# A change to a kernel

A Trainium2 kernel in raw Bass for eight cores. Each change is traced through the code before it is run; then its result is given, and at the end why.

## The inputs

From the reference program:

~~~python
kernel_name = 'mk_seq_preln_d1_jaxref_1024_f81518'
def setup_inputs(seed: int = 0):
    np.random.seed(seed)
    _w = jnp.asarray
    def _L0_attn_setup():
        import jax, jax.numpy as jnp
        import numpy as np
        EPS = 1e-08
        key = jax.random.key(seed)
        k0, k1, k2, k3 = jax.random.split(key, 4)
        B, S, D = (8, 2048, 1024)
        scale = 1.0 / np.sqrt(D)
        x = jax.random.normal(k0, (B, S, D), dtype=jnp.float32)
        Wq = jax.random.normal(k1, (D, D), dtype=jnp.float32) * scale
        Wk = jax.random.normal(k2, (D, D), dtype=jnp.float32) * scale
        Wv = jax.random.normal(k3, (D, D), dtype=jnp.float32) * scale
        return {'x': x, 'Wq': Wq, 'Wk': Wk, 'Wv': Wv}
    _L0_attn_in = _L0_attn_setup()
    def _L0_ffn_setup():
        import jax, jax.numpy as jnp
        import numpy as np
        BLOCK = 16
        _GRID = jnp.array([0.0, 0.5, 1.0, 1.5, 2.0, 3.0, 4.0, 6.0], dtype=jnp.float32)
        _MID = jnp.array([0.25, 0.75, 1.25, 1.75, 2.5, 3.5, 5.0], dtype=jnp.float32)
        def fp4_quant_dequant(x):
            shape = x.shape
            xb = x.reshape(shape[:-1] + (shape[-1] // BLOCK, BLOCK))
            scale = jnp.max(jnp.abs(xb), axis=-1, keepdims=True) / 6.0
            scale = jnp.maximum(scale, jnp.float32(1e-12))
            xn = xb / scale
            idx = jnp.searchsorted(_MID, jnp.abs(xn))
            q = _GRID[idx] * jnp.sign(xn) * scale
            return q.reshape(shape)
        def fp4_linear(x, w):
            xq = fp4_quant_dequant(x)
            wq = fp4_quant_dequant(w)
            return jnp.einsum('bsk,nk->bsn', xq, wq)
        key = jax.random.key(seed)
        k1, k2, k3, k4 = jax.random.split(key, 4)
        H, I = (1024, 2816)
        x = jax.random.normal(k1, (4, 4096, H), dtype=jnp.float32)
        w_gate = jax.random.normal(k2, (I, H), dtype=jnp.float32) * 0.02
        w_up = jax.random.normal(k3, (I, H), dtype=jnp.float32) * 0.02
        w_down = jax.random.normal(k4, (H, I), dtype=jnp.float32) * 0.02
        return {'x': x, 'w_gate': w_gate, 'w_up': w_up, 'w_down': w_down}
    _L0_ffn_in = _L0_ffn_setup()
    _d = {
        "L0_attn_x": _L0_attn_in["x"],
        "L0_attn_Wq": _L0_attn_in["Wq"],
        "L0_attn_Wk": _L0_attn_in["Wk"],
        "L0_attn_Wv": _L0_attn_in["Wv"],
        "L0_ffn_w_gate": _L0_ffn_in["w_gate"],
        "L0_ffn_w_up": _L0_ffn_in["w_up"],
        "L0_ffn_w_down": _L0_ffn_in["w_down"],
    }
    _x0 = _d["L0_attn_x"]
    _d["L0_attn_x"] = jax.random.normal(jax.random.fold_in(jax.random.key(seed), 1), (32, 2048, 1024), dtype=_x0.dtype)
    del _x0
    return _d
~~~

## The kernel

This version passes the check below. Parts that the changes do not touch are left out, as marked.

~~~python
import numpy as np
import ml_dtypes
import contextlib
import concourse.bass as bass
import concourse.mybir as mybir
from concourse.bass_utils import run_bass_kernel_spmd
dt = mybir.dt
F32, F16, I16 = dt.float32, dt.float16, dt.int16
ALU = mybir.AluOpType
ACT = mybir.ActivationFunctionType
AX = mybir.AxisListType
D = 1024
DFF = 2816
NCORES = 8
_c = np.float64(np.pi) / 512.0
PI_HI = float(np.float32(_c))
PI_LO = float(np.float32(_c - np.float64(np.float32(_c))))
SCALE_UP = 16384.0
ACT_CONSTS = [1e-8]
INV_N2 = 2.0 / 1024.0
_CONST_CACHE = {}
# ... lines 22 to 37 stand in the diff
    NT = nb * (seq // 128)
    NCH = seq // 128
    rows = nb * seq
    nc = bass.Bass("TRN2", target_bir_lowering=False)
    h_x = nc.dram_tensor("x", [rows, D], F32, kind="ExternalInput").ap()
    h_wq = nc.dram_tensor("wq", [D, D], F32, kind="ExternalInput").ap()
    h_wk = nc.dram_tensor("wk", [D, D], F32, kind="ExternalInput").ap()
    h_wv = nc.dram_tensor("wv", [D, D], F32, kind="ExternalInput").ap()
# ... lines 46 to 52 stand in the diff
    h_wuT = nc.dram_tensor("wuT", [128, 8 * DFF], F16, kind="Internal").ap()
    h_wdT = nc.dram_tensor("wdT", [128, 22 * D], F16, kind="Internal").ap()
    es = contextlib.ExitStack()
    SB = lambda n, s, d=F32: es.enter_context(nc.sbuf_tensor(n, s, d))
    SEM = lambda n: es.enter_context(nc.semaphore(n))
    cpool = SB("cpool", [128, len(ACT_CONSTS)])
    for i, v in enumerate(ACT_CONSTS):
        nc.const_aps.register(F32, v, cpool[:, i:i + 1])
    u16 = SB("u16", [128, 128], F16)
    r16 = SB("r16", [128, 128], F16)
    mhalf = SB("mhalf", [128, 1])
    NXA = 6
    NQ = 2
    stats = SB("stats", [128, 12])
# ... lines 67 to 77 stand in the diff
    rs2 = [SB(f"rs2_{r}", [128, 1]) for r in range(2)]
    nm2 = [SB(f"nm2_{r}", [128, 1]) for r in range(2)]
    xbm = SB("xbm", [128, 64])
    xsd = SB("xsd", [128, 64])
    xiv = SB("xiv", [128, 64])
    hbm = SB("hbm", [128, 64])
    hsd = SB("hsd", [128, 64])
    hiv = SB("hiv", [128, 64])
    PSA = [es.enter_context(nc.psum_tensor(f"psa{i}", [128, D], F32)) for i in range(3)]
# ... lines 87 to 100 stand in the diff
        fkq = [SA(f"fkq_{r}", [128, 2, D], F16) for r in range(2)]
        qraw = [SA(f"qraw_{i}", [128, D]) for i in range(2)]
        qn = SA("qn", [128, D], F16)
        q16 = [SA(f"q16_{i}", [128, D], F16) for i in range(2)]
# ... lines 105 to 111 stand in the diff
        uu = SA("uu", [128, 2, D])
        nn = SA("nn", [128, 2, 514], F16)
        kq = [SA(f"kq_{r}", [128, 2, D], F16) for r in range(2)]
        z_s = [SA(f"z_{r}", [128, D], F16) for r in range(2)]
        zx = SA("zx", [128, D], F16)
        wx = SA("wx", [128, D], F16)
        w_s = [SA(f"w_{r}", [128, D], F16) for r in range(2)]
        wT = [SA(f"wT_{r}", [128, 8, 128], F16) for r in range(2)]
    SB2 = SB
    WuT = SB2("wuT_sb", [128, 8 * DFF], F16)
    WdT = SB2("wdT_sb", [128, 22 * D], F16)
    NX = 5
    xr = [SB2(f"xr_{i}", [128, D]) for i in range(1, NX)]
    xr = [SB2("xr_0", [128, D])] + xr
    xf = SB2("xf", [128, D])
    xn = SB2("xn", [128, D], F16)
    xq = [SB2(f"xq_{r}", [128, D], F16) for r in range(2)]
    xqT = [SB2(f"xqT_{r}", [128, 8, 128], F16) for r in range(2)]
    sil = [SB2(f"sil_{i}", [128, 512]) for i in range(3)]
    hf = [SB2(f"hf_{m}", [128, 1024]) for m in range(3)]
    hn = SB2("hn", [128, 1024], F16)
    hq = [SB2(f"hq_{m}", [128, 1024], F16) for m in range(2)]
    hqT = [SB2(f"hqT_{r}", [128, 22, 128], F16) for r in range(2)]
    JCH = [(o, min(512, DFF - o)) for o in range(0, DFF, 512)]
    SEC = [(0, 1024), (1024, 1024), (2048, 768)]
    NJ = len(JCH)
    jobs = [("u", i, 0, D) for i in range(22)] + [("g", i, 0, D) for i in range(22)]
    for i in range(8):
        for off in range(0, DFF, D):
            jobs.append(("d", i, off, min(D, DFF - off)))
    NW = len(jobs)
    h_wsrc = {"g": h_wg, "u": h_wu, "d": h_wd}
    NQST = [sum(1 for j in range(r, NW, 2) if jobs[j][0] != "g") for r in range(2)]
    NPRE = 8
    def jobs_of(i):
        if i < 0:
            return list(range(NPRE))
        return [NPRE + i] if NPRE + i < NW else []
    PRO = NT - 3
# ... lines 151 to 163 stand in the diff
    s_un, s_z, s_w, s_x2 = map(SEM, ("un", "z", "w", "x2"))
# ... lines 165 to 170 stand in the diff
    s_wd = [SEM(f"wd{m}") for m in range(3)]
    s_xr = [SEM(f"xr{i}") for i in range(NX)]
    s_bn2, s_rs2, s_xf = map(SEM, ("bn2", "rs2", "xf"))
    s_xqz = SEM("xqz")
    s_xqT = [SEM(f"xqT{r}") for r in range(2)]
    s_hqT = [[SEM(f"hqT{r}{m}") for m in range(3)] for r in range(2)]
    s_gu, s_sil, s_h, s_hqz = map(SEM, ("gu", "sil", "h", "hqz"))
    s_dn, s_res = map(SEM, ("dn", "res"))
    s_out = [SEM(f"out{i}") for i in range(NX)]
    def b3(ap):
# ... lines 181 to 186 stand in the diff
        nbk = w // 16
        v.tensor_reduce(bm[:, 0:nbk], b3(src), AX.X, ALU.max,
                        apply_absolute_value=True).then_inc(sem, 1)
        v.wait_ge(sem, base + 1)
        v.tensor_scalar(sd[:, 0:nbk], bm[:, 0:nbk], SCALE_UP / 6.0, SCALE_UP * 1e-12,
                        ALU.mult, ALU.max).then_inc(sem, 1)
        v.wait_ge(sem, base + 2)
        v.reciprocal(iv[:, 0:nbk], sd[:, 0:nbk]).then_inc(sem, 1)
        v.wait_ge(sem, base + 3)
        v.tensor_tensor(b3(dst), b3(src), bc(iv[:, 0:nbk], nbk), ALU.mult).then_inc(sem, 1)
    def quant_bits(v, n16, sem, base):
        bits = n16.bitcast(I16)
        v.wait_ge(sem, base + 4)
        v.tensor_scalar(bits, bits, 255.0, None, ALU.add).then_inc(sem, 1)
        v.wait_ge(sem, base + 5)
        v.tensor_scalar(bits, bits, -512, None, ALU.bitwise_and).then_inc(sem, 1)
    def quant_b(v, n16, sd, dst, w, sem, base):
        nbk = w // 16
        quant_bits(v, n16, sem, base)
        v.wait_ge(sem, base + 6)
        v.tensor_tensor(b3(dst), b3(n16), bc(sd[:, 0:nbk], nbk), ALU.mult).then_inc(sem, 1)
    def row(t):
        return t * 128
    def xrload(sp, t):
        if t >= NX:
            sp.wait_ge(s_out[t % NX], 16 * (t // NX))
        sp.wait_ge(s_st[t % NXA], 16 * (t // NXA + 1))
# ... lines 214 to 219 left out
    def wu_load(g):
        for j, (o, w) in enumerate(JCH):
            g.dma_start(WuT[:, 8 * o:8 * (o + w)], h_wuT[:, 8 * o:8 * (o + w)]).then_inc(s_wu[j], 16)
    def wd_load(g):
        for m, (o, w) in enumerate(SEC):
# ... lines 225 to 241 left out
            hT(t, 2)
        for i in range(NX):
            n = len(range(i, NT, NX))
            if n:
                sp.wait_ge(s_out[i], 16 * n)
    def stats2(g, t):
        r = t % 2
        g.wait_ge(s_bn2, 3 * t + 3)
        if t >= 2:
            g.wait_ge(s_xf, t - 1)
        g.tensor_scalar(ve2[r][:], mv2[r][:, 1:2], 1e-5, None, ALU.add).then_inc(s_rs2, 1)
        g.wait_ge(s_rs2, 3 * t + 1)
        g.tensor_tensor(rs2[r][:], ve2[r][:], mhalf[:], ALU.pow).then_inc(s_rs2, 1)
        g.wait_ge(s_rs2, 3 * t + 2)
# ... lines 256 to 262 stand in the diff
            g.wait_ge(s_res, t + 1)
            g.dma_start(h_out[row(t):row(t) + 128, :], xr[t % NX][:]).then_inc(s_out[t % NX], 16)
        stats2(g, 1)
        xstore(g, NT - 1)
        g.wait_ge(s_inv, NT)
        for i in range(NXA):
            g.wait_ge(s_st[i], 16 * len(range(i, NT, NXA)))
        wd_load(g)
        for t in range(NT):
            if t >= 2:
                store(t - 2)
            if t + 2 < NT:
                stats2(g, t + 2)
        store(NT - 2)
        store(NT - 1)
    def xnorm(s, t):
        s.wait_ge(s_rs2, 3 * t + 3)
# ... lines 280 to 286 stand in the diff
        def silu(t, j):
            o, w = JCH[j]
            n = NJ * t + j
            s.wait_ge(s_gu, n + 1)
            if n >= 3:
                s.wait_ge(s_h, n - 2)
            s.activation(sil[n % 3][:, 0:w], PSF(n)[:, 0:w], ACT.Silu).then_inc(s_sil, 1)
        for t in range(NT):
            for j in range(NJ):
                silu(t, j)
                if j == 0 and t == 0:
                    xnorm(s, 1)
                if j == (4 if t == 0 else 2) and t + 2 < NT:
# ... lines 300 to 309 left out
    def xquant_a(v, t):
        v.wait_ge(s_xf, t + 1)
        if t >= 1:
            v.wait_ge(s_xqz, 7 * t)
        quant_a(v, xf[:], xbm, xsd, xiv, xn[:], D, s_xqz, 7 * t)
    def xquant_b(v, t):
        if t >= 2:
            v.wait_ge(s_xqT[t % 2], 16 * (t // 2))
        elif t == 0:
            for r in range(2):
                v.wait_ge(s_qT[r], 16 * len(range(r, NW, 2)))
        quant_b(v, xn[:], xsd, xq[t % 2][:], D, s_xqz, 7 * t)
    def inv_dst(t):
# ... lines 323 to 332 stand in the diff
            n = NJ * t + j
            m = j // 2
            v.wait_ge(s_sil, n + 1)
            if t >= 1:
                v.wait_ge(s_hqz, 7 * (3 * (t - 1) + m) + 4)
            v.tensor_tensor(hf[m][:, o - 1024 * m:o - 1024 * m + w], sil[n % 3][:, 0:w],
                            PSF(n)[:, 512:512 + w], ALU.mult).then_inc(s_h, 1)
        def hquant_a(t, m):
            o, w = SEC[m]
            n = 3 * t + m
            v.wait_ge(s_h, NJ * t + 2 * m + 2)
            if n >= 1:
                v.wait_ge(s_hqz, 7 * n)
            quant_a(v, hf[m][:, 0:w], hbm, hsd, hiv, hn[:, 0:w], w, s_hqz, 7 * n)
        def hquant_b(t, m):
            o, w = SEC[m]
            n = 3 * t + m
            if n >= 2:
                t2, m2 = divmod(n - 2, 3)
                v.wait_ge(s_hqT[t2 % 2][m2], 16 * (t2 // 2 + 1))
            quant_b(v, hn[:, 0:w], hsd, hq[n % 2][:, 0:w], w, s_hqz, 7 * n)
        def tail(t):
            v.wait_ge(s_dn, t + 1)
            v.tensor_tensor(xr[t % NX][:], xr[t % NX][:], PSD[:], ALU.add).then_inc(s_res, 1)
# ... lines 357 to 391 left out
            hquant_b(t, 1)
            hquant_a(t, 2)
            hquant_b(t, 2)
        tail(NT - 2)
        tail(NT - 1)
    def PSF(n):
        return PSA[(n + NT + 2) % 3]
    def gu(pe, t, j):
        o, w = JCH[j]
        n = NJ * t + j
        r = t % 2
        if j == 0:
            pe.wait_ge(s_xqT[r], 16 * (t // 2 + 1))
# ... lines 405 to 411 stand in the diff
            pe.wait_ge(s_h, n - 2)
        for kk in range(8):
            pe.matmul(PSF(n)[:, 0:w], xqT[r][:, kk, :],
                      WgT[:, kk * DFF + o: kk * DFF + o + w],
                      start=(kk == 0), stop=(kk == 7))
            mm = pe.matmul(PSF(n)[:, 512:512 + w], xqT[r][:, kk, :],
                           WuT[:, 8 * o + kk * w: 8 * o + (kk + 1) * w],
                           start=(kk == 0), stop=(kk == 7))
        mm.then_inc(s_gu, 1)
    def ffn_tensor(pe):
        def down(t):
            r = t % 2
            for m in range(3):
                pe.wait_ge(s_hqT[r][m], 16 * (t // 2 + 1))
                if t == 0:
                    pe.wait_ge(s_wd[m], 16)
# ... lines 428 to 434 stand in the diff
                                   WdT[:, gk * D + hh * 512: gk * D + (hh + 1) * 512],
                                   start=(gk == 0), stop=(gk == 21))
            mm.then_inc(s_dn, 1)
        for t in range(NT):
            for j in range(NJ):
                if t > 0 or j > 2:
                    gu(pe, t, j)
            if t >= 1:
                down(t - 1)
        down(NT - 1)
    block = es.enter_context(nc.Block())
    def sync(sp):
        def xload(t):
            i = t % NXA
            if t >= NXA:
                sp.wait_ge(s_st[i], 16 * (t // NXA))
            sp.dma_start(x_sb[i][:], h_x[row(t):row(t) + 128, :]).then_inc(s_x[i], 16)
        def xlT(t):
            r = t % 2
            sp.wait_ge(s_xln, t + 1)
            if t >= 2:
                sp.wait_ge(s_v, t - 1)
            sp.dma_start_transpose(xlnT[r][:], xln[r][:]).then_inc(s_xlT[r], 16)
        def wTr(t):
            r = t % 2
            sp.wait_ge(s_w, 4 * t + 4)
            if t >= 2:
                sp.wait_ge(s_inv, t - 1)
            sp.dma_start_transpose(wT[r][:], w_s[r][:]).then_inc(s_wT[r], 16)
# ... lines 464 to 476 stand in the diff
                if nst(j, r) > 0:
                    sp.wait_ge(s_qst[r], 16 * nst(j, r))
                dst = qT[r][:, 0:wid // 128, :]
            sp.dma_start_transpose(dst, q16[r][:, 0:wid]).then_inc(s_qT[r], 16)
        def qstore(j):
            m, i, off, wid = jobs[j]
            r = j % 2
            if m == "g":
                return
            sp.wait_ge(s_qT[r], 16 * (j // 2 + 1))
            if m == "u":
                o, w = JCH[i * 128 // 512]
                c = i * 128 - o
                dst = h_wuT[:, 8 * o:8 * (o + w)].rearrange("p (k n) -> p k n", k=8)[:, :, c:c + 128]
            else:
                k0 = off // 128
                dst = h_wdT.rearrange("p (k n) -> p k n", k=22)[:, k0:k0 + wid // 128,
# ... lines 494 to 518 stand in the diff
        sp.wait_ge(s_gpe, 24)
        prev = []
        for i in range(NT + 1):
            if i + 2 < NT:
                xload(i + 2)
            cur = jobs_of(i)
            for j in prev:
                qtrans(j)
            if i == PRO + 2:
                xqtr(sp, 0)
            if 1 <= i and i + 1 < NT:
                xlT(i + 1)
            for j in prev:
                qstore(j)
# ... lines 533 to 536 left out
            if i == NT:
                sp.wait_ge(s_v, NT)
                xrload(sp, 1)
                xrload(sp, 2)
            if i >= 1:
                wTr(i - 1)
            for j in cur:
                if j + 2 < NW:
                    qload(j + 2)
            prev = cur
        ffn_sync(sp)
    def gpsimd(g):
        for i, cv in enumerate(ACT_CONSTS):
# ... lines 550 to 572 stand in the diff
                            ALU.add).then_inc(s_ua, 1)
# ... lines 574 to 586 stand in the diff
            if i == NT:
                g.wait_ge(s_v, NT)
                wu_load(g)
# ... lines 590 to 596 stand in the diff
                wq_scale(j)
            if i == PRO:
                stats2(g, 0)
        ffn_gpsimd(g)
    def scalar(s):
        def normx(t):
# ... lines 603 to 627 stand in the diff
            r = i % 2
            s.wait_ge(s_k, i + 1)
            if i >= 2:
                s.wait_ge(s_un, 2 * (i - 1))
            s.copy(fkq[r][:, 0, :], PSA[(4 * i) % 3][:]).then_inc(s_ek, 1)
            if 1 <= i and i + 1 < NT:
                normx(i + 1)
            s.wait_ge(s_q, i + 1)
            s.copy(fkq[r][:, 1, :], PSA[(4 * i + 1) % 3][:]).then_inc(s_eq, 1)
            s.wait_ge(s_ek, i + 1)
            s.wait_ge(s_eq, i + 1)
            if i >= 1:
                s.wait_ge(s_ch, 4 * i)
# ... lines 641 to 644 left out
            s.copy(fv[r][:], PSA[(4 * i + 2) % 3][:]).then_inc(s_ev, 1)
            u = uu[:, :, 0:513]
            s.wait_ge(s_ua, i + 1)
            s.activation(u, u, ACT.Ln).then_inc(s_ch, 1)
            s.wait_ge(s_ch, 4 * i + 1)
            s.activation(u, u, ACT.Exp, scale=0.5).then_inc(s_ch, 1)
            s.wait_ge(s_ch, 4 * i + 2)
            s.activation(u, u, ACT.Ln, bias=1e-8, scale=1.0).then_inc(s_ch, 1)
            s.wait_ge(s_ch, 4 * i + 3)
            if i >= 1:
                s.wait_ge(s_un, 2 * i)
            s.activation(nn[:, :, 0:513], u, ACT.Exp, scale=-1.0).then_inc(s_ch, 1)
            if i == PRO:
# ... lines 658 to 684 stand in the diff
            if t >= 1:
                v.wait_ge(s_rs, 4 * t)
            v.bn_stats(stats[:, 0:6], x_sb[i][:, 0:512]).then_inc(s_bn, 1)
# ... lines 688 to 700 stand in the diff
            r = t % 2
            v.wait_ge(s_ch, 4 * t + 4)
            if t >= 2:
                v.wait_ge(s_w, 4 * (t - 1))
            v.tensor_tensor(kq[r][:, :, 0:513], fkq[r][:, :, 0:513], nn[:, :, 0:513],
                            ALU.mult).then_inc(s_un, 1)
            v.tensor_tensor(kq[r][:, :, 513:1024], fkq[r][:, :, 513:1024], nn[:, :, 1:512],
                            ALU.mult).then_inc(s_un, 1)
        def half2(ap):
            return ap.rearrange("p (h f) -> p h f", h=2)
        def zmul(t):
            r = t % 2
            k_, f_, z_ = kq[r][:, 0, :], fv[r][:], z_s[r]
# ... lines 714 to 722 left out
            v.tensor_tensor(z_[:], k_, f_, ALU.mult).then_inc(s_z, 1)
            v.tensor_tensor(half2(zx[:]), half2(k_), half2(f_)[:, ::-1, :], ALU.mult).then_inc(s_z, 1)
            v.wait_ge(s_z, 4 * t + 1)
            v.tensor_tensor(z_[:, 1:512], z_[:, 1:512], z_[:, 513:1024], ALU.subtract).then_inc(s_z, 1)
            v.wait_ge(s_z, 4 * t + 3)
            v.tensor_tensor(z_[:, 513:1024], zx[:, 1:512], zx[:, 513:1024], ALU.add).then_inc(s_z, 1)
        def wmul(t):
            r = t % 2
            q_, w_ = kq[r][:, 1, :], w_s[r]
            v.wait_ge(s_cu, t + 1)
            if t >= 1:
                v.wait_ge(s_w, 4 * t)
            if t >= 2:
                v.wait_ge(s_wT[r], 16 * (t // 2))
            v.tensor_tensor(w_[:], PSD[:], q_, ALU.mult).then_inc(s_w, 1)
            v.tensor_tensor(half2(wx[:]), half2(PSD[:])[:, ::-1, :], half2(q_), ALU.mult).then_inc(s_w, 1)
            v.wait_ge(s_w, 4 * t + 1)
            v.tensor_tensor(w_[:, 1:512], w_[:, 1:512], w_[:, 513:1024], ALU.add).then_inc(s_w, 1)
# ... lines 741 to 758 stand in the diff
            if 1 <= i and i + 1 < NT:
                lnstat(i + 1)
            if i >= 1:
                unit(i - 1)
                zmul(i - 1)
            if i == NT:
                x2(v, NT - 2)
            js = jobs_of(i)
            for j in js:
                wq_a(j)
            if i >= 1:
                wmul(i - 1)
            for j in js:
                wq_b(j)
            if i == PRO:
                xstats(v, 0)
            if i == PRO + 1:
                xquant_a(v, 0)
                xquant_b(v, 0)
# ... lines 778 to 799 stand in the diff
            for kk in range(8):
                for hh in range(2):
                    mm = pe.matmul(
                        dst[:, hh * 512:(hh + 1) * 512], xlnT[r][:, kk, :],
                        G16[kn][:, kk * D + hh * 512: kk * D + (hh + 1) * 512],
                        start=(kk == 0), stop=(kk == 7))
            mm.then_inc(sem, 1)
        def cum(t):
            c = t % NCH
            r = t % 2
            pe.wait_ge(s_z, 4 * t + 4)
            if c == 0 and t >= 1:
                pe.wait_ge(s_w, 4 * t - 2)
            for hh in range(2):
                mm = pe.matmul(PSD[:, hh * 512:(hh + 1) * 512], u16[:],
                               z_s[r][:, hh * 512:(hh + 1) * 512],
                               start=(c == 0), stop=True, skip_group_check=True)
            mm.then_inc(s_cu, 1)
        def carry(t):
            c = t % NCH
            r = t % 2
            if c == NCH - 1:
                return
            pe.wait_ge(s_w, 4 * t + 2)
            for hh in range(2):
                mm = pe.matmul(PSD[:, hh * 512:(hh + 1) * 512], r16[:],
                               z_s[r][:, hh * 512:(hh + 1) * 512],
                               start=False, stop=True, skip_group_check=True)
            mm.then_inc(s_cr, 1)
        def inverse(t):
# ... lines 830 to 840 stand in the diff
        pe.wait_ge(s_g, 24)
        for i in range(NT):
            pe.wait_ge(s_xlT[i % 2], 16 * (i // 2 + 1))
# ... lines 844 to 863 stand in the diff
        gu(pe, 0, 1)
        gu(pe, 0, 2)
        inverse(NT - 1)
        ffn_tensor(pe)
    block.sync(sync)
    block.gpsimd(gpsimd)
    block.scalar(scalar)
    block.vector(vector)
    block.tensor(tensor)
    es.close()
    return nc
def kernel(L0_attn_x, L0_attn_Wq, L0_attn_Wk, L0_attn_Wv,
           L0_ffn_w_gate, L0_ffn_w_up, L0_ffn_w_down):
    x = np.ascontiguousarray(np.asarray(L0_attn_x, dtype=np.float32))
# ... lines 878 to 881 left out
    com = {
        "wq": np.ascontiguousarray(np.asarray(L0_attn_Wq, dtype=np.float32)),
        "wk": np.ascontiguousarray(np.asarray(L0_attn_Wk, dtype=np.float32)),
        "wv": np.ascontiguousarray(np.asarray(L0_attn_Wv, dtype=np.float32)),
        "wg": np.ascontiguousarray(np.asarray(L0_ffn_w_gate, dtype=np.float32)),
        "wu": np.ascontiguousarray(np.asarray(L0_ffn_w_up, dtype=np.float32)),
        "wd": np.ascontiguousarray(np.asarray(L0_ffn_w_down, dtype=np.float32)),
        "mf": cc["MF"], "u": cc["U"],
    }
    in_maps = []
    for c in range(NCORES):
        m = dict(com)
        m["x"] = np.ascontiguousarray(x[c * nb:(c + 1) * nb].reshape(nb * S, D))
        in_maps.append(m)
    res = run_bass_kernel_spmd(nc, in_maps, core_ids=list(range(NCORES)))
    out = np.concatenate(
        [np.asarray(r["out"], dtype=np.float32).reshape(nb, S, D)
         for r in res.results], axis=0)
    return out
~~~

## The check

Each version is built for the chip and then run in the instruction-level simulator with its race detector on. The run must end, and the outputs must be finite and agree with the reference within bounds. A version can fail by a data race, a semaphore race, a deadlock, NaN or inf, wrong values, a read of memory that it has not written, or a refusal by the build. The simulator fills memory that was never written with NaN and refuses most reads of bytes that still belong to an earlier tile. The race detector takes semaphore waits and drains, with what follows from them, as order. Queue order serves between TensorE's matmuls and transposes, except in the row-tile case below; on another engine it does not order a compute instruction's write after an earlier compute instruction's read, whatever the distance. It also counts as data races, when nothing orders them, two engines on one PSUM bank and 32-partition quadrant, reads included; two matmuls from different row tiles of one tiling mode into one bank and quadrant; and two Pool instructions in which different Q7 cores both read or both write the same 16 partitions, the cores being counted from each operand's start partition. A wait on an engine's compute instruction covers its earlier compute instructions. Most reads of SBUF or PSUM bytes last written under another tensor's name are refused, padding included.

## Change 1, to the kernel above

~~~diff
--- before.py
+++ after.py
@@ -22,16 +22,16 @@
 def host_consts():
     if _CONST_CACHE:
         return _CONST_CACHE
-    e = np.arange(1024, dtype=np.int64)
-    f = np.arange(513, dtype=np.int64)
-    ef = np.outer(e, f)
-    mc = ((256 - ef + 512) % 1024) - 512
-    ms = ((-ef + 512) % 1024) - 512
+    e = np.arange(512, dtype=np.int64)
+    f = np.concatenate([np.arange(0, 512, 2), np.arange(1, 512, 2)]).astype(np.int64)
+    fc = np.concatenate([f, [512]])
+    mc = ((256 - np.outer(e, fc) + 512) % 1024) - 512
+    ms = ((-np.outer(e, f[1:]) + 512) % 1024) - 512
     mc[mc == -512] = 0
     ms[ms == -512] = 0
-    MF = np.concatenate([mc, ms[:, 1:512]], axis=1).astype(np.int16)
+    MF = np.concatenate([mc, ms], axis=1).astype(np.int16)
     t = np.arange(128)
-    U = (t[:, None] <= t[None, :]).astype(np.float16)
+    U = ((t[:, None] <= t[None, :]) * (2.0 / 1024.0)).astype(np.float16)
     _CONST_CACHE.update(MF=MF, U=U)
     return _CONST_CACHE
 def build(nb, seq):
@@ -46,7 +46,7 @@
     h_wg = nc.dram_tensor("wg", [DFF, D], F32, kind="ExternalInput").ap()
     h_wu = nc.dram_tensor("wu", [DFF, D], F32, kind="ExternalInput").ap()
     h_wd = nc.dram_tensor("wd", [D, DFF], F32, kind="ExternalInput").ap()
-    h_mf = nc.dram_tensor("mf", [D, D], I16, kind="ExternalInput").ap()
+    h_mf = nc.dram_tensor("mf", [D // 2, D], I16, kind="ExternalInput").ap()
     h_u = nc.dram_tensor("u", [128, 128], F16, kind="ExternalInput").ap()
     h_out = nc.dram_tensor("out", [rows, D], F32, kind="ExternalOutput").ap()
     h_x2 = nc.dram_tensor("x2spill", [rows, D], F32, kind="Internal").ap()
@@ -67,11 +67,11 @@
     mv = SB("mv", [128, 2])
     vtmp = SB("vtmp", [128, 1])
     rsn = SB("rsn", [128, 1])
-    nmn = SB("nmn", [128, 1])
-    rp1 = SB("rp1", [128, 1])
+    nmn = SB("nmn", [128, NXA])
+    rp1 = SB("rp1", [128, NXA])
     qbm = SB("qbm", [128, 64])
     qinv = SB("qinv", [128, 64])
-    qsd = SB("qsd", [128, 64])
+    qsd = [SB(f"qsd_{r}", [128, 64]) for r in range(2)]
     st2 = [SB(f"st2_{r}", [128, 12]) for r in range(2)]
     mv2 = [SB(f"mv2_{r}", [128, 2]) for r in range(2)]
     ve2 = [SB(f"ve2_{r}", [128, 1]) for r in range(2)]
@@ -87,14 +87,17 @@
     PSD = es.enter_context(nc.psum_tensor("psd", [128, D], F32))
     with contextlib.ExitStack() as scope1:
         S1 = lambda n, s, d=F32: scope1.enter_context(nc.sbuf_tensor(n, s, d))
-        F16b = S1("f16b", [128, 8 * D], F16)
-        W16a = S1("w16a", [128, 8 * D], F16)
-        wraw = [S1(f"wraw_{i}", [128, D]) for i in range(3)]
+        F16b = S1("f16b", [128, 4 * D], F16)
+        We = [S1("we_0", [128, 4 * D], F16)]
+        Wo = [S1("wo_0", [128, 4 * D], F16)]
+        wf = [S1(f"wf_{i}", [128, 2, D]) for i in range(2)]
+        qnp = S1("qnp", [128, D], F16)
     WgT = SB("wgT", [128, 8 * DFF], F16)
     with contextlib.ExitStack() as scopeA:
         SA = lambda n, s, d=F32: scopeA.enter_context(nc.sbuf_tensor(n, s, d))
         G16 = {k: SA(f"g16_{k}", [128, 8 * D], F16) for k in "kqv"}
-        A16 = SA("a16", [128, 8 * D], F16)
+        A16 = SA("a16", [128, 8 * 512], F16)
+        wf.append(SA("wf_2", [128, 2, D]))
         x_sb = [SA(f"x_{i}", [128, D]) for i in range(NXA)]
         xln = [SA(f"xln_{r}", [128, D], F16) for r in range(2)]
         xlnT = [SA(f"xlnT_{r}", [128, 8, 128], F16) for r in range(2)]
@@ -105,7 +108,8 @@
         qT = [SA(f"qT_{i}", [128, 8, 128], F16) for i in range(2)]
         with contextlib.ExitStack() as scopeP:
             SP_ = lambda n, s, d=F32: scopeP.enter_context(nc.sbuf_tensor(n, s, d))
-            W16b = SP_("w16b", [128, 8 * D], F16)
+            We.append(SP_("we_1", [128, 4 * D], F16))
+            Wo.append(SP_("wo_1", [128, 4 * D], F16))
             angb = [SP_(f"angb_{r}", [128, D]) for r in range(2)]
             mfs = [SP_(f"mfs_{r}", [128, D], I16) for r in range(4)]
         fv = [SA(f"fv_{r}", [128, D], F16) for r in range(2)]
@@ -151,13 +155,13 @@
     assert NW - NPRE <= PRO - 1
     s_const, s_u, s_ang, s_sin = map(SEM, ("const", "u", "ang", "sin"))
     s_mf = [SEM(f"mf{i}") for i in range(4)]
-    s_wraw = [SEM(f"wraw{i}") for i in range(3)]
-    s_w16, s_gpe, s_g, s_r16 = map(SEM, ("w16", "gpe", "g", "r16"))
+    s_wf = [SEM(f"wf{i}") for i in range(3)]
+    s_we, s_wo, s_gpe, s_g, s_r16 = map(SEM, ("we", "wo", "gpe", "g", "r16"))
     s_aT = SEM("aT")
     s_a = SEM("a")
     s_x = [SEM(f"xld{i}") for i in range(NXA)]
     s_st = [SEM(f"st{i}") for i in range(NXA)]
-    s_bn, s_rs, s_xln, s_xa = map(SEM, ("bn", "rs", "xln", "xa"))
+    s_bn, s_rs, s_xln = map(SEM, ("bn", "rs", "xln"))
     s_xlT = [SEM(f"xlT{r}") for r in range(2)]
     s_k, s_q, s_v, s_cu, s_cr, s_inv = map(SEM, ("k", "q", "v", "cu", "cr", "inv"))
     s_ek, s_eq, s_ev, s_sq, s_ua, s_ch = map(SEM, ("ek", "eq", "ev", "sq", "ua", "ch"))
@@ -165,6 +169,7 @@
     s_wT = [SEM(f"wT{r}") for r in range(2)]
     s_qld = [SEM("qld0"), SEM("qld1")]
     s_qz = SEM("qz")
+    s_qs = SEM("qs")
     s_qT = [SEM("qT0"), SEM("qT1")]
     s_qst = [SEM("qst0"), SEM("qst1")]
     s_wu = [SEM(f"wu{j}") for j in range(NJ)]
@@ -181,6 +186,11 @@
         return ap.rearrange("p (b k) -> p b k", k=16)
     def bc(ap, n):
         return ap.unsqueeze(2).broadcast_to((128, n, 16))
+    def by_half(ap):
+        return ap.rearrange("p (h g f) -> p g h f", h=2, g=2)
+    QZ, QM = 6, 4
+    def qnb(j):
+        return qnp if j < NPRE and j % 2 == 1 else qn
     def nst(j, r):
         return sum(1 for i in range(r, j, 2) if jobs[i][0] != "g")
     def quant_a(v, src, bm, sd, iv, dst, w, sem, base):
@@ -256,7 +266,7 @@
         g.tensor_scalar(nm2[r][:], mv2[r][:, 0:1], rs2[r][:], -1.0, ALU.mult,
                         ALU.mult).then_inc(s_rs2, 1)
     def xstore(g, t):
-        g.wait_ge(s_x2, t + 1)
+        g.wait_ge(s_x2, 3 * t + 3)
         g.dma_start(h_x2[row(t):row(t) + 128, :], x_sb[t % NXA][:]).then_inc(s_st[t % NXA], 16)
     def ffn_gpsimd(g):
         def store(t):
@@ -280,7 +290,7 @@
         if t >= 1:
             s.wait_ge(s_xqz, 7 * (t - 1) + 4)
         else:
-            s.wait_ge(s_qz, 7 * NW)
+            s.wait_ge(s_qs, NW)
         s.activation(xf[:], xr[t % NX][:], ACT.Identity, bias=nm2[t % 2][:],
                      scale=rs2[t % 2][:]).then_inc(s_xf, 1)
     def ffn_scalar(s):
@@ -323,10 +333,20 @@
         return PSA[(4 * t + 11) % 3] if t < NT - 1 else PSD
     def x2(v, t):
         i = t % NXA
+        ev, od = inv_dst(t)[:, 0:512], inv_dst(t)[:, 512:1024]
+        x = x_sb[i]
+        x3 = x[:].rearrange("p (h n) -> p h n", h=2)
         v.wait_ge(s_inv, t + 1)
-        v.wait_ge(s_xa, t + 1)
-        v.scalar_tensor_tensor(x_sb[i][:], inv_dst(t)[:], INV_N2, x_sb[i][:], ALU.mult,
+        v.wait_ge(s_xln, t + 1)
+        v.wait_ge(s_rs, 4 * t + 4)
+        v.scalar_tensor_tensor(x3, x3, rp1[:, i:i + 1],
+                               ev.unsqueeze(1).broadcast_to((128, 2, 512)), ALU.mult,
                                ALU.add).then_inc(s_x2, 1)
+        v.wait_ge(s_x2, 3 * t + 1)
+        v.scalar_tensor_tensor(x[:, 0:512], x[:, 0:512], nmn[:, i:i + 1], od, ALU.add,
+                               ALU.add).then_inc(s_x2, 1)
+        v.scalar_tensor_tensor(x[:, 512:1024], x[:, 512:1024], nmn[:, i:i + 1], od, ALU.add,
+                               ALU.subtract).then_inc(s_x2, 1)
     def ffn_vector(v):
         def hmul(t, j):
             o, w = JCH[j]
@@ -405,7 +425,7 @@
         if t == 0:
             pe.wait_ge(s_wu[j], 16)
         if n < 2:
-            pe.wait_ge(s_x2, NT - 2 + n)
+            pe.wait_ge(s_x2, 3 * (NT - 2 + n))
         elif n == 2:
             pe.wait_ge(s_ev, NT)
         else:
@@ -428,7 +448,7 @@
             if t >= 1:
                 pe.wait_ge(s_res, t)
             else:
-                pe.wait_ge(s_x2, NT)
+                pe.wait_ge(s_x2, 3 * NT)
             for gk in range(22):
                 for hh in range(2):
                     mm = pe.matmul(PSD[:, hh * 512:(hh + 1) * 512], hqT[r][:, gk, :],
@@ -464,13 +484,13 @@
         def qload(j):
             m, i, off, wid = jobs[j]
             if j >= 2:
-                sp.wait_ge(s_qz, 7 * (j - 2) + 4)
+                sp.wait_ge(s_qz, QZ * (j - 2) + QM)
             sp.dma_start(qraw[j % 2][:, 0:wid],
                          h_wsrc[m][i * 128:(i + 1) * 128, off:off + wid]).then_inc(s_qld[j % 2], 16)
         def qtrans(j):
             m, i, off, wid = jobs[j]
             r = j % 2
-            sp.wait_ge(s_qz, 7 * j + 7)
+            sp.wait_ge(s_qs, j + 1)
             if m == "g":
                 dst = WgT[:].rearrange("p (k n) -> p k n", k=8)[:, :, i * 128:(i + 1) * 128]
             else:
@@ -494,25 +514,31 @@
                                                                 i * 128:(i + 1) * 128]
             sp.dma_start(dst, qT[r][:, 0:wid // 128, :]).then_inc(s_qst[r], 16)
         sp.dma_start(u16[:], h_u).then_inc(s_u, 16)
-        for ki, h_w in enumerate((h_wk, h_wq, h_wv)):
-            for ec in range(8):
-                i = ki * 8 + ec
-                if i >= 3:
-                    sp.wait_ge(s_w16, i - 2)
-                sp.dma_start(wraw[i % 3][:], h_w[ec * 128:(ec + 1) * 128, :]).then_inc(s_wraw[i % 3], 16)
-            if ki == 0:
-                xload(0)
-                xload(1)
-                sp.wait_ge(s_sin, 8)
-                for ec in range(8):
+        def wload(i):
+            ki, c = divmod(i, 4)
+            if i >= 3:
+                sp.wait_ge(s_wo, i - 2)
+            src = (h_wk, h_wq, h_wv)[ki].rearrange("(h e) d -> e h d", h=2)
+            sp.dma_start(wf[i % 3][:], src[c * 128:(c + 1) * 128, :, :]).then_inc(s_wf[i % 3], 16)
+        for i in range(4):
+            wload(i)
+        xload(0)
+        xload(1)
+        for j in range(NPRE):
+            wload(4 + j)
+            qload(j)
+            if j == 1:
+                sp.wait_ge(s_sin, 4)
+                for ec in range(4):
                     sp.dma_start_transpose(
                         A16[:].rearrange("p (k n) -> p k n", k=8)[:, :, ec * 128:(ec + 1) * 128],
                         F16b[:, ec * D:(ec + 1) * D]).then_inc(s_aT, 16)
-        qload(0)
-        qload(1)
+            if j >= 2:
+                qtrans(j - 2)
+                qstore(j - 2)
         xlT(0)
         xlT(1)
-        for j in range(NPRE):
+        for j in range(NPRE - 2, NPRE):
             qload(j + 2)
             qtrans(j)
             qstore(j)
@@ -550,23 +576,18 @@
             g.memset(cpool[:, i:i + 1], cv).then_inc(s_const, 1)
         g.memset(mhalf[:], -0.5).then_inc(s_const, 1)
         g.wait_ge(s_const, len(ACT_CONSTS) + 1)
-        def stats_xa(t):
+        def ln_scale(t):
             i = t % NXA
             g.wait_ge(s_bn, 3 * t + 3)
             if t >= 1:
                 g.wait_ge(s_xln, t)
-                g.wait_ge(s_xa, t)
             g.tensor_scalar(vtmp[:], mv[:, 1:2], 1e-5, None, ALU.add).then_inc(s_rs, 1)
             g.wait_ge(s_rs, 4 * t + 1)
             g.tensor_tensor(rsn[:], vtmp[:], mhalf[:], ALU.pow).then_inc(s_rs, 1)
             g.wait_ge(s_rs, 4 * t + 2)
-            g.tensor_scalar(nmn[:], mv[:, 0:1], rsn[:], -1.0, ALU.mult,
+            g.tensor_scalar(nmn[:, i:i + 1], mv[:, 0:1], rsn[:], -1.0, ALU.mult,
                             ALU.mult).then_inc(s_rs, 1)
-            g.tensor_scalar(rp1[:], rsn[:], 1.0, None, ALU.add).then_inc(s_rs, 1)
-            g.wait_ge(s_rs, 4 * t + 4)
-            g.wait_ge(s_xln, t + 1)
-            g.tensor_scalar(x_sb[i][:], x_sb[i][:], rp1[:], nmn[:], ALU.mult,
-                            ALU.add).then_inc(s_xa, 1)
+            g.tensor_scalar(rp1[:, i:i + 1], rsn[:], 1.0, None, ALU.add).then_inc(s_rs, 1)
         def usum(t):
             g.wait_ge(s_sq, t + 1)
             g.tensor_tensor(uu[:, :, 1:512], uu[:, :, 1:512], uu[:, :, 513:1024],
@@ -574,13 +595,13 @@
         def wq_scale(j):
             m, i, off, wid = jobs[j]
             nbk = wid // 16
-            g.wait_ge(s_qz, 7 * j + 6)
+            g.wait_ge(s_qz, QZ * j + QZ)
             if j >= 2:
                 g.wait_ge(s_qT[j % 2], 16 * (j // 2))
-            g.tensor_tensor(b3(q16[j % 2][:, 0:wid]), b3(qn[:, 0:wid]), bc(qsd[:, 0:nbk], nbk),
-                            ALU.mult).then_inc(s_qz, 1)
-        stats_xa(0)
-        stats_xa(1)
+            g.tensor_tensor(b3(q16[j % 2][:, 0:wid]), b3(qnb(j)[:, 0:wid]),
+                            bc(qsd[j % 2][:, 0:nbk], nbk), ALU.mult).then_inc(s_qs, 1)
+        ln_scale(0)
+        ln_scale(1)
         for j in jobs_of(-1):
             wq_scale(j)
         for i in range(NT + 2):
@@ -590,7 +611,7 @@
             if i >= 3:
                 xstore(g, i - 3)
             if 1 <= i and i + 1 < NT:
-                stats_xa(i + 1)
+                ln_scale(i + 1)
             if i < NT:
                 usum(i)
             for j in jobs_of(i):
@@ -603,25 +624,24 @@
             s.wait_ge(s_rs, 4 * t + 3)
             if t >= 2:
                 s.wait_ge(s_xlT[t % 2], 16 * (t // 2))
-            s.activation(xln[t % 2][:], x_sb[t % NXA][:], ACT.Identity, bias=nmn[:],
-                         scale=rsn[:]).then_inc(s_xln, 1)
+            s.activation(xln[t % 2][:], x_sb[t % NXA][:], ACT.Identity,
+                         bias=nmn[:, t % NXA:t % NXA + 1], scale=rsn[:]).then_inc(s_xln, 1)
         def evac_g(n):
             s.wait_ge(s_gpe, n + 1)
             kn, dc = "kqv"[n // 8], n % 8
-            s.copy(G16[kn][:, dc * D:(dc + 1) * D], PSA[n % 3][:]).then_inc(s_g, 1)
+            s.copy(by_half(G16[kn][:, dc * D:(dc + 1) * D]),
+                   PSA[n % 3][:].rearrange("p (g h f) -> p g h f", g=2, h=2)).then_inc(s_g, 1)
         for ec in range(4):
             s.dma_start(mfs[ec][:], h_mf[ec * 128:(ec + 1) * 128, :]).then_inc(s_mf[ec], 16)
         s.wait_ge(s_const, len(ACT_CONSTS) + 1)
-        for ec in range(8):
+        for ec in range(4):
             s.wait_ge(s_ang, 2 * ec + 2)
             s.activation(F16b[:, ec * D:(ec + 1) * D], angb[ec % 2][:], ACT.Sin).then_inc(s_sin, 1)
-            if ec + 4 < 8:
-                s.dma_start(mfs[ec][:], h_mf[(ec + 4) * 128:(ec + 5) * 128, :]).then_inc(s_mf[ec], 16)
         for n in range(24):
             evac_g(n)
+            if n == 7:
+                normx(0)
             if n == 11:
-                normx(0)
-            if n == 15:
                 normx(1)
         s.wait_ge(s_g, 24)
         for i in range(NT):
@@ -658,27 +678,28 @@
                 xnorm(s, 0)
         ffn_scalar(s)
     def vector(v):
-        def wcast(i):
-            ki, ec = i // 8, i % 8
-            W16 = W16b if ki == 1 else W16a
-            v.wait_ge(s_wraw[i % 3], 16 * (i // 3 + 1))
+        def wfold(i):
+            ki, c = divmod(i, 4)
+            r = ki % 2
+            v.wait_ge(s_wf[i % 3], 16 * (i // 3 + 1))
             if ki == 2:
                 v.wait_ge(s_gpe, 8)
-            v.tensor_copy(W16[:, ec * D:(ec + 1) * D], wraw[i % 3][:]).then_inc(s_w16, 1)
+            v.tensor_tensor(We[r][:, c * D:(c + 1) * D], wf[i % 3][:, 0, :], wf[i % 3][:, 1, :],
+                            ALU.add).then_inc(s_we, 1)
+            v.tensor_tensor(Wo[r][:, c * D:(c + 1) * D], wf[i % 3][:, 0, :], wf[i % 3][:, 1, :],
+                            ALU.subtract).then_inc(s_wo, 1)
         v.wait_ge(s_u, 16)
-        v.tensor_scalar(r16[:], u16[:], -1.0, 1.0, ALU.mult, ALU.add).then_inc(s_r16, 1)
-        for ec in range(8):
+        v.tensor_scalar(r16[:], u16[:], -1.0, INV_N2, ALU.mult, ALU.add).then_inc(s_r16, 1)
+        for ec in range(4):
             r = ec % 2
-            v.wait_ge(s_mf[ec % 4], 16 * (ec // 4 + 1))
+            v.wait_ge(s_mf[ec], 16)
             if ec >= 2:
                 v.wait_ge(s_sin, ec - 1)
-            v.tensor_scalar(angb[r][:], mfs[ec % 4][:], PI_HI, None, ALU.mult).then_inc(s_ang, 1)
+            v.tensor_scalar(angb[r][:], mfs[ec][:], PI_HI, None, ALU.mult).then_inc(s_ang, 1)
             v.wait_ge(s_ang, 2 * ec + 1)
-            v.scalar_tensor_tensor(angb[r][:], mfs[ec % 4][:], PI_LO, angb[r][:], ALU.mult,
+            v.scalar_tensor_tensor(angb[r][:], mfs[ec][:], PI_LO, angb[r][:], ALU.mult,
                                    ALU.add).then_inc(s_ang, 1)
-            wcast(ec)
-        for i in range(8, 16):
-            wcast(i)
+            wfold(ec)
         def lnstat(t):
             i = t % NXA
             v.wait_ge(s_x[i], 16 * (t // NXA + 1))
@@ -688,13 +709,42 @@
             v.bn_stats(stats[:, 6:12], x_sb[i][:, 512:1024]).then_inc(s_bn, 1)
             v.wait_ge(s_bn, 3 * t + 2)
             v.bn_aggr(mv[:], stats[:]).then_inc(s_bn, 1)
-        for i in range(16, 24):
-            if i == 16:
+        def wq_a(j):
+            m, i, off, wid = jobs[j]
+            nbk = wid // 16
+            src, sd, iv, dst = qraw[j % 2][:, 0:wid], qsd[j % 2], qinv, qnb(j)[:, 0:wid]
+            v.wait_ge(s_qld[j % 2], 16 * (j // 2 + 1))
+            if j >= 1:
+                v.wait_ge(s_qz, QZ * j)
+            if j >= NPRE:
+                v.wait_ge(s_qs, j)
+            elif j >= 2:
+                v.wait_ge(s_qs, j - 1)
+            v.tensor_reduce(qbm[:, 0:nbk], b3(src), AX.X, ALU.max,
+                            apply_absolute_value=True).then_inc(s_qz, 1)
+            v.wait_ge(s_qz, QZ * j + 1)
+            v.tensor_scalar(sd[:, 0:nbk], qbm[:, 0:nbk], SCALE_UP / 6.0, SCALE_UP * 1e-12,
+                            ALU.mult, ALU.max).then_inc(s_qz, 1)
+            v.wait_ge(s_qz, QZ * j + 2)
+            v.reciprocal(iv[:, 0:nbk], sd[:, 0:nbk]).then_inc(s_qz, 1)
+            v.wait_ge(s_qz, QZ * j + 3)
+            v.tensor_tensor(b3(dst), b3(src), bc(iv[:, 0:nbk], nbk), ALU.mult).then_inc(s_qz, 1)
+        def wq_b(j):
+            m, i, off, wid = jobs[j]
+            bits = qnb(j)[:, 0:wid].bitcast(I16)
+            v.wait_ge(s_qz, QZ * j + QM)
+            v.tensor_scalar(bits, bits, 255.0, None, ALU.add).then_inc(s_qz, 1)
+            v.wait_ge(s_qz, QZ * j + QM + 1)
+            v.tensor_scalar(bits, bits, -512, None, ALU.bitwise_and).then_inc(s_qz, 1)
+        for j in range(NPRE):
+            wfold(4 + j)
+            if j == 1:
                 lnstat(0)
-            if i == 22:
+            if j == 3:
                 lnstat(1)
-            wcast(i)
-        v.wait_ge(s_aT, 16 * 8)
+            wq_a(j)
+            wq_b(j)
+        v.wait_ge(s_aT, 16 * 4)
         A3 = A16[:].rearrange("p (k n) -> p k n", k=8)
         v.tensor_scalar(A3[0:1, 0:8:4, :], A3[0:1, 0:8:4, :], 0.5, None, ALU.mult).then_inc(s_a, 1)
         def unit(t):
@@ -741,18 +791,6 @@
             v.wait_ge(s_w, 4 * t + 3)
             v.tensor_tensor(w_[:, 513:1024], wx[:, 1:512], wx[:, 513:1024],
                             ALU.subtract).then_inc(s_w, 1)
-        def wq_a(j):
-            m, i, off, wid = jobs[j]
-            v.wait_ge(s_qld[j % 2], 16 * (j // 2 + 1))
-            if j >= 1:
-                v.wait_ge(s_qz, 7 * j)
-            quant_a(v, qraw[j % 2][:, 0:wid], qbm, qsd, qinv, qn[:, 0:wid], wid, s_qz, 7 * j)
-        def wq_b(j):
-            m, i, off, wid = jobs[j]
-            quant_bits(v, qn[:, 0:wid], s_qz, 7 * j)
-        for j in jobs_of(-1):
-            wq_a(j)
-            wq_b(j)
         for i in range(NT + 1):
             if i >= 3:
                 x2(v, i - 3)
@@ -778,22 +816,22 @@
         ffn_vector(v)
     def tensor(pe):
         for ki in range(3):
-            W16 = W16b if ki == 1 else W16a
+            we, wo = We[ki % 2], Wo[ki % 2]
             for dc in range(8):
                 n = 8 * ki + dc
                 if n >= 3:
                     pe.wait_ge(s_g, n - 2)
-                for ec in range(8):
+                for c in range(4):
                     if dc == 0:
-                        pe.wait_ge(s_w16, 8 * ki + ec + 1)
+                        pe.wait_ge(s_wo, 4 * ki + c + 1)
                         if ki == 0:
-                            pe.wait_ge(s_sin, ec + 1)
-                    for hh in range(2):
-                        mm = pe.matmul(
-                            PSA[n % 3][:, hh * 512:(hh + 1) * 512],
-                            W16[:, ec * D + dc * 128: ec * D + (dc + 1) * 128],
-                            F16b[:, ec * D + hh * 512: ec * D + (hh + 1) * 512],
-                            start=(ec == 0), stop=(ec == 7))
+                            pe.wait_ge(s_sin, c + 1)
+                    table = by_half(F16b[:, c * D:(c + 1) * D])
+                    pe.matmul(PSA[n % 3][:, 0:512], we[:, c * D + dc * 128:c * D + (dc + 1) * 128],
+                              table[:, 0], start=(c == 0), stop=(c == 3))
+                    mm = pe.matmul(PSA[n % 3][:, 512:1024],
+                                   wo[:, c * D + dc * 128:c * D + (dc + 1) * 128],
+                                   table[:, 1], start=(c == 0), stop=(c == 3))
                 mm.then_inc(s_gpe, 1)
         def proj(t, kn, dst, sem):
             r = t % 2
@@ -830,11 +868,11 @@
             r = t % 2
             pe.wait_ge(s_wT[r], 16 * (t // 2 + 1))
             dst = inv_dst(t)
-            for kk in range(8):
-                for hh in range(2):
+            for hh, blocks in enumerate(((0, 1, 4, 5), (2, 3, 6, 7))):
+                for kk in blocks:
                     mm = pe.matmul(dst[:, hh * 512:(hh + 1) * 512], wT[r][:, kk, :],
-                                   A16[:, kk * D + hh * 512: kk * D + (hh + 1) * 512],
-                                   start=(kk == 0), stop=(kk == 7))
+                                   A16[:, kk * 512:(kk + 1) * 512],
+                                   start=(kk == blocks[0]), stop=(kk == blocks[3]))
             mm.then_inc(s_inv, 1)
         pe.wait_ge(s_r16, 1)
         pe.wait_ge(s_a, 1)
@@ -844,20 +882,21 @@
             if i >= 1:
                 pe.wait_ge(s_eq, i)
             proj(i, "k", PSA[(4 * i) % 3], s_k)
+            if i >= 2:
+                carry(i - 2)
             if i >= 1:
                 pe.wait_ge(s_ev, i)
             proj(i, "q", PSA[(4 * i + 1) % 3], s_q)
             if i >= 3:
-                pe.wait_ge(s_x2, i - 2)
+                pe.wait_ge(s_x2, 3 * (i - 2))
             proj(i, "v", PSA[(4 * i + 2) % 3], s_v)
             if i >= 1:
                 cum(i - 1)
             if i >= 2:
                 pe.wait_ge(s_ek, i + 1)
                 inverse(i - 2)
-            if i >= 1:
-                carry(i - 1)
         gu(pe, 0, 0)
+        carry(NT - 2)
         pe.wait_ge(s_eq, NT)
         inverse(NT - 2)
         cum(NT - 1)
~~~

### Trace

1. The hunks, in order.
 - `host_consts`: table is now 512 rows, with columns in the order even then odd frequencies; `U` carries 2/1024.
 - `h_mf` halved to [512, 1024].
 - `nmn`, `rp1` become [128, 6]; `qsd` becomes two buffers.
 - Scopes: `F16b` halved; `We`, `Wo`, `wf`, `qnp` replace `W16a`, `W16b`, `wraw`; `A16` halved; `wf_2` in scopeA.
 - Semaphores: `s_wf`, `s_we`, `s_wo`, `s_qs` new; `s_wraw`, `s_w16`, `s_xa` gone.
 - `by_half`, `QZ=6`, `QM=4`, `qnb` new.
 - `xstore`, `x2`, `gu`, `down`: `s_x2` now counts 3 per tile. `xnorm(0)` waits `s_qs`.
 - Sync: `wload`, with weight jobs 0..7 interleaved into setup.
 - Pool: `ln_scale` replaces `stats_xa`; `wq_scale` increments `s_qs`.
 - Scalar: four Sin chunks, permuted evacuation, `normx` at n = 7 and 11.
 - Vector: `wfold`; jobs 0..7 interleaved with `wfold(4 + j)` and `lnstat`.
 - Tensor: folded transform, split inverse, `carry` one iteration later.

2. Table order. `fc` gives 256 even, 256 odd, then 512; `ms` gives 255 even and 256 odd, in all 1024 columns. Position p in 1..511 still pairs with 512+p, as `unit`, `zmul` and `wmul` need. `by_half` picks 0-255 and 512-767 for g=0 and the rest for g=1. Frequency 512 is even and falls in g=0. W[e]+W[e+512] serves even frequencies and the difference serves odd ones. The evacuation writes G16 back in the (h g f) order. The algebra closes.

3. Inverse. Blocks (0, 1, 4, 5) are the even positions and (2, 3, 6, 7) the odd ones, each summed into its own bank with one start and one stop. `x2` forms x·rp1+ev, then (x+nmn)+od in the low half and (x+nmn)−od in the high half, which is right for n and n+512. The factor 2/1024 moved into `U` and `r16`, and 2^-9 is exact in fp16. The two later operations wait for `3 * t + 1`, so the in-place chain is ordered.

4. Does `ln_scale` lose an order with its `s_rs, 4 * t + 4` wait? The pow of tile t writes `rsn`, read by `rp1` of tile t−1. It stands behind `g.wait_ge(s_rs, 4 * t + 1)`, which needs all four increments of tile t−1, so it is ordered. Slot reuse of `nmn` and `rp1` is six tiles away: `s_bn` of tile t comes from Vector after `x2(t-4)`. That closes too.

5. `carry` moved. At iteration i, `carry(i - 2)` precedes `cum(i - 1)` on the PE and waits `s_w, 4 * t + 2`, which is both PSD reads of that tile. `carry(NT - 2)` precedes `cum(NT - 1)`. The accumulation order is kept. The `zmul` wait lines are left out.

6. Space. Base buffers come to about 3328 B (new `qsd` included), WgT 45056, scopeA up to `qT` 124928, and the tail from `fv` 38920. The total is 212232 B against about 212992 usable (208 KiB, as the Trainium skill's SBUF page gives it). Rounding the small tensors to 32 B adds about 440 and still fits. Old scope1 used 45056 B and the new one 43008, so WgT at 45056 still covers it. The FFN phase totals 209152. The fit is tight, but no printed line breaks it.

7. Weight folding. `wload(i)` waits `s_wo, i - 2`, the fold of i−3 that last read slot i%3. `wfold` for ki=2 waits `s_gpe, 8` before overwriting `We[0]` and `Wo[0]`. The PE waits `s_wo, 4 * ki + c + 1`; the earlier `s_we` operation is on the same engine and covered. First trips: `wload(3)` needs `wfold(0)`, which needs mfs 0 and wf 0 only. This starts.

8. Job counts. `wq_a` adds 4 and `wq_b` adds 2 to `s_qz`, matching QZ=6 and QM=4. `qload(j)` waits 6(j−2)+4, when `qraw` has been read. For `qn`, `qnp` and `qsd` reuse, job j in 2..7 waits `s_qs, j - 1`, which is the scaling of j−2. Job 8 on waits `s_qs, j`. The buffers are safe. Can each of those waits be met from where it stands?

9. Vector's order, by hand. After the four angle trips:
 - j=0: `wfold(4)`, `wq_a(0)`, `wq_b(0)`. No `s_qs` wait.
 - j=1: `wfold(5)`, `lnstat(0)` (s_bn reaches 3), `wq_a(1)`, `wq_b(1)`. No `s_qs` wait.
 - j=2: `wfold(6)`, then `wq_a(2)`, which takes `elif j >= 2: v.wait_ge(s_qs, j - 1)`, that is s_qs ≥ 1.
 - j=3: `wfold(7)`, `lnstat(1)` (s_bn reaches 6), and so on.

10. Who raises `s_qs` to 1? Only `wq_scale` increments it, on Pool. Pool's order is `ln_scale(0)`, `ln_scale(1)`, then `for j in jobs_of(-1): wq_scale(j)`. `ln_scale(0)` waits `s_bn, 3`, which Vector meets at j=1. `ln_scale(1)` opens with `g.wait_ge(s_bn, 3 * t + 3)`, that is s_bn ≥ 6. Only `lnstat(1)` can supply counts 4 to 6, and it stands on Vector at j=3, behind `wq_a(2)`.

11. Is there a way around? Vector at j=2 holds for s_qs ≥ 1. Pool holds for s_bn ≥ 6 ahead of `wq_scale(0)`. Each engine's stream is in order, and a wait stops what follows it. No other printed line increments `s_bn` or `s_qs`: the only `s_bn` increments are the three in `lnstat`, the only `s_qs` increment the one in `wq_scale`. `jobs_of(-1)` is jobs 0..7, so job 2 is in the setup loop. In the old order both `lnstat` calls preceded every `wq_a`, so there was no cycle.

12. The others pile up behind. Sync at j=2 issues `wload(6)` and `qload(2)`, then `qtrans(0)` waits `s_qs, 1`. Scalar evacuates the first eight G tiles, runs `normx(0)` (its `s_rs, 3` is met) and goes on. s_xln reaches 1, which removes Pool's other condition but not the `s_bn` one. The PE stops at ki=1, c=3, as `wfold(7)` never runs. Nothing in these streams feeds either semaphore of the cycle.

13. Could something else be met first? The accesses before the stall are the angle trips, folds 0..6, jobs 0 and 1 and the A transposes. Each is behind a wait: `angb` on `s_sin`, `F16b` transposes on `s_sin, 4`, `qsd[0]` and `qsd[1]` each written once. Sin arguments lie within ±π. The three-dimensional moving operand `table[:, 0]` has 512 elements for a 512-column output in one bank; whether the builder wants equal shapes is not shown by any printed line.

14. Weighing. The wait cycle between Vector's job 2 and Pool's second `ln_scale` is certain on every schedule, since it rests only on program order and counts. The tight space and the operand shape are mere possibilities. The forecast is that the run stops with the engines waiting on each other, during the setup, before any output row is stored.

Verdict before the run: it deadlocks (chance of passing: 3 in 100).

### Result

The version deadlocked.

~~~text
DeadlockException: Deadlock detected!
simulate(): machine quiescent with 5 timeline(s) still parked — deadlock:
  Core 0: PL waits for DVE, DVE waits for PL.
  Core 0: PL is stuck at I-1949 (EventSemaphore, just before kernel.py:584): bn (Sem130) is 3 and must be >= 6. DVE I-6527 (BNStats, kernel.py:708) would add 1, but comes 17 instructions after I-6510, where DVE is stuck; 188 more instructions would add to it.
  Core 0: DVE is stuck at I-6510 (EventSemaphore, just before kernel.py:723): qs (Sem156) is 0 and must be >= 1. PL I-1958 (TensorTensor, kernel.py:601) would add 1, but comes 9 instructions after I-1949, where PL is stuck; 67 more instructions would add to it.
  Core 0: SP is stuck at I-69 (EventSemaphore, just before kernel.py:500): qs (Sem156) is 0 and must be >= 1. PL I-1958 (TensorTensor, kernel.py:601) would add 1, but comes 9 instructions after I-1949, where PL is stuck; 67 more instructions would add to it.
  Core 0: ACT is stuck at I-3535 (EventSemaphore, just before kernel.py:632): gpe (Sem113) is 8 and must be >= 9. PE I-15582 (Matmult, kernel.py:832) would add 1, but comes 2 instructions after I-15580, where PE is stuck; 15 more instructions would add to it.
  Core 0: PE is stuck at I-15580 (EventSemaphore, just before kernel.py:830): wo (Sem112) is 7 and must be >= 8. DVE I-6524 (TensorTensor, kernel.py:689) would add 1, but comes 14 instructions after I-6510, where DVE is stuck; 4 more instructions would add to it.
~~~

## Trying a fix

Steps 10 and 11 found it: DVE stops at qs 0 of 1 in job 2, PL at bn 3 of 6. The repair must put `lnstat(1)` before `wq_a(2)`; at `j == 2` it also precedes `wfold(7)`, whose load SP issues behind `qtrans(0)`.

~~~diff
--- before.py
+++ after.py
@@ -741,5 +741,5 @@
             if j == 1:
                 lnstat(0)
-            if j == 3:
+            if j == 2:
                 lnstat(1)
             wq_a(j)
~~~

`wfold(6)` needs only a load that SP issues before `qtrans(0)`. `lnstat(1)` then waits for s_rs 4, which `ln_scale(0)` supplies, and `normx(0)` needs only the first eight groups, so Pool reaches `wq_scale(0)`. Later jobs wait for scalings two back. No buffer or count changes. The remaining risk is a race or a wrong value in the later, never-reached main loop, such as the moved `carry` against left-out `zmul` waits; by the printed counts it looks sound. Chance of passing: 85 in 100.

The patched version passed the check.

The run confirms that the deadlock is gone and that nothing hidden behind it fails the check; the patched version was not run on a chip. The patch cures the fault, giving up only the later place of `lnstat(1)`.

The cause's "must" is too strong: Pool could run `wq_scale(0)` before `ln_scale(1)`. The forecast's "only" omits `normx(0)`'s wait for `s_rs` 3, and from job 8 `wq_a` waits for the scaling one back.

## Why change 1 failed

The deciding rule comes from the code and the message: a wait holds everything behind it on its engine. In the kernel before the change both `lnstat` calls preceded every `wq_a`, which protected the same Pool order. A chip would hang too (not run); the Trainium skill's page on debugging hangs names unsatisfiable semaphore waits as a cause.

The trace in hindsight. The forecast was right, and by the true cause. Steps 9 to 11 decided it. Step 12's forecasts for PE and SP match the message.

Step 7, "needs mfs 0 and wf 0 only", is false: Vector's stream first passes `v.wait_ge(s_u, 16)`. Step 13's list, "The accesses before the stall are the angle trips, folds 0..6, jobs 0 and 1 and the A transposes", is too short: `gpe` is 8, so eight transform groups ran too, besides `lnstat(0)`, `ln_scale(0)` and `normx(0)`.

The build and the patched version's pass settle the doubts over space and the operand shape for builder and simulator. Step 5 left `zmul`'s unprinted waits open; the pass shows no fault there in the simulator.

To carry over. When setup work from two chains is interleaved on one engine, walk the partner engine's stream in its unchanged order, and check that each new wait's increment does not stand behind a wait that this engine feeds only later.
